# A change to a kernel

A Trainium2 kernel in raw Bass. Each change is traced through the code before it is run; then its result is given, and at the end why.

## The inputs

From the reference program:

~~~python
kernel_name = 'mk_sandwich_d1_jaxref_r4_fa1a62'
~~~

The reference program's inputs, by name, type and shape:

~~~text
L0_attn_x: float32 [32, 512, 256]
L0_attn_Wq: float32 [256, 256]
L0_attn_Wk: float32 [256, 256]
L0_attn_Wv: float32 [256, 256]
L0_attn_Wo: float32 [256, 256]
L0_attn_W_down_kv: float32 [256, 64]
L0_attn_W_up_k: float32 [64, 256]
L0_attn_W_up_v: float32 [64, 256]
L0_ffn_weight: float32 [256, 256]
~~~

## The kernel

This version passes the check below. Parts that the changes do not touch are left out, as marked.

~~~python
from contextlib import ExitStack
import math
import numpy as np
import concourse.bass as bass
from concourse import mybir
ALU = mybir.AluOpType
ACT = mybir.ActivationFunctionType
AX = mybir.AxisListType
F32 = mybir.dt.float32
F16 = mybir.dt.float16
BF16 = mybir.dt.bfloat16
I32 = mybir.dt.int32
P = 128
# ... lines 14 to 20 left out
class Batch:
    def __init__(self, loop, offset, buffers, half=None, back=None):
        self.loop, self.offset, self.buffers, self.half, self.back = loop, offset, buffers, half, back
        self.rows = slice(0, 4) if half is None else slice(2 * half, 2 * half + 2)
        self.columns = slice(128 * self.rows.start, 128 * self.rows.stop)
        self.tiles = range(self.rows.start, self.rows.stop)
        self.last_part = 1 if half is None else half
        self.number = buffers * loop + offset
        self.slot = offset % buffers
        self.turn = loop + offset // buffers
        self.loads = self.number + (2 if buffers == 1 else 0)
        self.made = self.number + (1 if buffers == 1 else 0)
    def other(self, distance):
        return Batch(self.loop, self.offset + distance, self.buffers)
    @property
    def done(self):
# ... lines 37 to 43 stand in the diff
    **dict.fromkeys(("xT", "lat", "q", "k", "v", "q_split", "k_split"), "pre"),
# ... lines 45 to 51 stand in the diff
STEPS = 32
TENSOR_STEPS = {
    1: [("z", 0, 0), ("z", 1, 0), ("pv_end", 3, 0)], 3: [("xT", 0, 0), ("pv_end", 3, 1)], 5: [("xT", 1, 0), ("pv_end", 3, 2)],
# ... lines 55 to 66 stand in the diff
    8: [("heads_end", 3)], 10: [("lat", 0), ("q_split", 0), ("z_moments",)],
    15: [("x1_low", 0), ("x1_low", 1), ("k_split", 0), ("den_invert",), ("k_split", 1)], 17: [("v", 0)],
    18: [("heads", 0), ("act_scales",)], 20: [("v", 1), ("x_stats",), ("x_moments",), ("q_split", 1)], 25: [("heads", 1)],
    26: [("quantize",)], 27: [("y", 0)], 28: [("y", 1), ("y_stats",), ("y_moments",), ("heads", 2)],
# ... lines 71 to 89 stand in the diff
    ("x1_moments", 2, None), ("z_stats", 3, None), ("den_invert", 1, None), ("z_moments", 3, None), ("x1_low", 2, None, 0),
    ("x1_low", 2, None, 1), ("act_scales", 2, None), ("quantize", 2, None), ("y", 1, None, 0), ("y_stats", 1, 0), ("y_moments", 1, 0),
    ("y", 1, None, 1), ("y_stats", 1, 1), ("x1_make", 1, 0), ("y_moments", 1, 1), ("z", 2, None, 0), ("x1_stats", 1, 0),
    ("x1_moments", 1, 0), ("z", 2, None, 1), ("x1_make", 1, 1), ("x1_stats", 1, 1), ("x1_moments", 1, 1), ("z_stats", 2, None),
    ("z_moments", 2, None), ("x1_low", 1, 0, 0), ("x1_low", 1, 1, 1), ("act_scales", 1, 0), ("act_scales", 1, 1), ("quantize", 1, 0),
    ("quantize", 1, 1), ("z", 1, None, 0), ("z_stats", 1, 0), ("z_moments", 1, 0), ("z", 1, None, 1), ("z_stats", 1, 1),
    ("z_moments", 1, 1),
]
POOL_CLOSING = [
    ("x1_apply", 2, None), ("rstd4", 3, None), ("add_out", 3, None), ("heads_normalize", 1, 0), ("heads_normalize", 1, 1),
    ("rstd2", 1, 0), ("rstd2", 1, 1), ("x1_apply", 1, 0), ("x1_apply", 1, 1), ("rstd4", 2, None), ("add_out", 2, None), ("rstd4", 1, 0),
    ("rstd4", 1, 1), ("add_out", 1, 0), ("add_out", 1, 1),
# ... lines 102 to 108 stand in the diff
    table, age = {}, [0, 0, 0]
    for n, (stage, part, _) in enumerate(ORDER_ALL, 1):
        if (stage, part) in table:
            continue
        if stage in ("k", "v"):
# ... lines 114 to 117 left out
            table[stage, part] = age.index(min(age))
            age[table[stage, part]] = n
    return table
BANK = bank_table()
# ... lines 122 to 128 stand in the diff
CLOSING_BANKS = 7
CLOSING_BANK = closing_banks()
# ... lines 131 to 137 stand in the diff
OFF_UNITS = (
    ((0, RISE, 1, 3, 0), (1, FALL, 0, 1, 384)),
    ((1, RISE, 2, 2, 0), (2, FALL, 0, 2, 256)),
    ((2, RISE, 3, 1, 0), (3, FALL, 0, 3, 128)),
# ... lines 142 to 161 left out
):
    B, S, D = x.shape
    LAT = W_down.shape[1]
    H = 16
    HD = D // H
    DC = D // P
    T = S // P
# ... lines 169 to 178 left out
    with ExitStack() as ctx:
        def sb(name, shape, dt=F32):
            return ctx.enter_context(nc.sbuf_tensor(name, shape, dt))
        def sem(name):
# ... lines 183 to 185 left out
        misc_ps = ctx.enter_context(nc.psum_tensor("misc_ps", [P, 3, S], F32))
        def tokens(bank):
            return whole(bank).rearrange("p (t n) -> p t n", t=2)
        def whole(bank):
            return misc_ps[:, bank, :] if bank < 3 else scores_ps[:, bank - 3, :]
# ... lines 191 to 198 stand in the diff
            at = (tile - ver) * P
            return ver, slice(at, at + tiles * P)
        wq = sb("wq", [P, DC, D])
# ... lines 202 to 207 left out
        ident_bf = sb("ident_bf", [P, P], BF16)
# ... lines 209 to 215 left out
        zero = sb("zero", [P, 1])
# ... lines 217 to 221 left out
        xT = sb("xT", [P, DC, S])
# ... lines 223 to 245 left out
        q_int = x1_hl[:, 0].rearrange("p c n -> p (c n)").bitcast(BF16).rearrange("p (t n) -> p t n", t=T)
        q_intT = x1_hl[:, 1].rearrange("p c n -> p (c n)").bitcast(BF16).rearrange("p (c n) -> p c n", c=DC)
# ... lines 248 to 253 left out
                      var_eps=sb(f"ln{n}_var_eps", [P, T]), root=sb(f"ln{n}_root", [P, T]), rstd=sb(f"ln{n}_rstd", [P, T]),
                      neg_mean=sb(f"ln{n}_neg_mean", [P, T]), shift=sb(f"ln{n}_shift", [P, T]))
              for n in (1, 2, 3, 4)}
# ... lines 257 to 262 stand in the diff
        q_full, q_head = q_flat[:, 0:DC * S].rearrange("p (c n) -> p c n", c=DC), q_flat[:, DC * S:(DC + 1) * S]
        k_full, k_head = k_flat[:, 0:DC * S].rearrange("p (c n) -> p c n", c=DC), k_flat[:, DC * S:(DC + 1) * S]
        row_max = absmax
# ... lines 266 to 284 left out
        tern_o = weight_in(q_int)
# ... lines 286 to 298 left out
        first_loaded, second_loaded, rest_loaded, constants = map(sem, ("first_loaded", "second_loaded", "rest_loaded", "constants"))
        ffn_loaded = sem("ffn_loaded")
        setup_dve, setup_pe, setup_act = map(sem, ("setup_dve", "setup_pe", "setup_act"))
        x_loaded = sem("x_loaded")
        res_loaded, out_stored = sem("res_loaded"), sem("out_stored")
        ln_stats, ln_moments, ln_eps_added, ln_rstd, ln_ready = (
            {n: sem(f"ln{n}_{what}") for n in ln} for what in ("stats_done", "moments_done", "eps_added", "rstd_done", "ready"))
        in_psum = {s: sem(f"{s}_in_psum") for s in PARTS}
        taken = {s: sem(f"{s}_taken") for s in PARTS}
        def part_count(stage, b, part):
# ... lines 309 to 314 stand in the diff
            "z_var_scaled", "z_rstd", "z_shift", "square_ready", "ws_steps", "g_max_raw"))
        den_ready, heads_compacted = sem("den_ready"), sem("heads_compacted")
        q_stored, k_stored = [sem("q_stored0"), sem("q_stored1")], [sem("k_stored0"), sem("k_stored1")]
        rep_spread = [sem("rep_spread0"), sem("rep_spread1")]
        scores_ready, diag_decayed, off_probs, diag_probs, pv_done, heads_taken = map(sem, (
            "scores_ready", "diag_decayed", "off_probs", "diag_probs", "pv_done", "heads_taken"))
        den_gathered, den_inverted, den_returned, den_spread_done, heads_ready = map(sem, (
            "den_gathered", "den_inverted", "den_returned", "den_spread_done", "heads_ready"))
        g_copied, g_scored, g_clamped, g_decayed, g_max, g_probs, g_turned, g_probsT, g_pv, g_taken = map(sem, (
# ... lines 324 to 337 left out
        def run_pipeline(eng, iteration, enter_loop=None):
            def one(i):
                iteration(0, i, {group: 0 <= i + distance < B for group, distance in DISTANCE_OF.items()})
# ... lines 341 to 343 left out
            with eng.Fori(0, (B - 6) // 2) as loop:
# ... lines 345 to 348 left out
            for i in range(B - 2, B):
                one(i)
        def closing(back, half=None):
            return Batch(0, B - back, 2, half, back)
        @block.sync
        def _(sp):
# ... lines 355 to 369 left out
            for dst, src in first:
                sp.dma_start(dst, src).then_inc(first_loaded, 16)
            sp.wait_ge(first_loaded, 16 * FIRST)
            for dst, src in second:
                sp.dma_start(dst, src).then_inc(second_loaded, 16)
            for dst, src in rest:
                sp.dma_start(dst, src).then_inc(rest_loaded, 16)
            def gather_den(b, heads_done, opened=0):
                sp.wait_ge(heads_done, opened + count(HQ, b, HQ))
                for g in range(4):
                    row = W32 * g + HD
                    sp.dma_start(den_dram[0, :, g], heads[row:row + 1, :, :]).then_inc(den_gathered, 16)
            def pack_den(b):
                sp.wait_ge(den_gathered, count(64, b, 64))
                packed = den_dram[0].rearrange("a g (s c) -> (a g s) c", s=8)
                sp.dma_start(den_packed[:], packed).then_inc(den_ready, 16)
            def compact(b, half, heads_done, opened=0):
                sp.wait_ge(heads_done, opened + count(HQ, b, 2 * (half + 1)))
                for g in range(4):
                    row = 64 * half + HD * g
                    sp.dma_start(heads_c[row:row + HD], heads[W32 * g:W32 * g + HD, 2 * half:2 * half + 2, :])\
                        .then_inc(heads_compacted, 16)
            def return_den(b):
                sp.wait_ge(den_inverted, b.number + 1)
                packed = den_dram[1].rearrange("a g (s c) -> (a g s) c", s=8)
                sp.dma_start(packed, den_inv[:]).then_inc(den_returned, 16)
            def spread_den(b):
                sp.wait_ge(den_returned, count(16, b, 16))
                for half in range(2):
                    for g in range(4):
                        row = 64 * half + HD * g
                        src = den_dram[1, 2 * half:2 * half + 2, g].unsqueeze(0).to_broadcast([HD, 2, S])
                        sp.dma_start(den_spread[row:row + HD], src).then_inc(den_spread_done, 16)
# ... lines 403 to 408 stand in the diff
            def store_k(b, c):
                sp.wait_ge(split_done, count(len(SPLITS), b, SPLITS.index(("k", c)) + 1))
                sp.dma_start(k_dram[c], k_hl[:, c]).then_inc(k_stored[c], 16)
            def spread(b, c):
                scored = STEPS * (c + 1) // 2
                if not (isinstance(b.number, int) and b.number == 0):
                    sp.wait_ge(scores_ready, count(STEPS, b.other(-1), scored))
                sp.wait_ge(q_stored[c], 16 * (b.number + 1))
# ... lines 417 to 419 left out
                for again in range(2):
                    sp.dma_start(q_rep[again:P:2, mine].rearrange("p a v n -> p a (v n)"), q_rows).then_inc(rep_spread[c], 16)
                sp.wait_ge(k_stored[c], 16 * (b.number + 1))
# ... lines 423 to 429 stand in the diff
                b = Batch(loop, offset, 2)
                for group, step, *part in SYNC_STEPS:
                    if present[group]:
                        if step == "compact" and part[0] == 0 and present["a"]:
                            sp.wait_ge(in_psum["y"], part_count("y", b.other(-1), 1))
                        steps[step](b.other(DISTANCE_OF[group]), *part)
            def opening_batch(b):
                store_q(b, 0)
                store_k(b, 0)
                spread(b, 0)
                store_k(b, 1)
                store_q(b, 1)
            opening_batch(Batch(0, 0, 2))
            def fast_path():
                run_pipeline(sp, iteration)
# ... lines 445 to 450 stand in the diff
                    sp.wait_ge(k_stored[c], 16)
                with sp.Fori(0, B) as i:
                    b = Batch(i, 0, 1)
                    gather_den(b, g_taken, OPEN)
                    compact(b, 0, g_taken, OPEN)
                    compact(b, 1, g_taken, OPEN)
# ... lines 457 to 464 stand in the diff
            mm = nc.tensor.matmul
            holder = [None] * CLOSING_BANKS
            def await_taken(stage, part, b):
                opened = OPEN if stage == "z" else 0
                if not (isinstance(b.number, int) and b.number < 0):
                    pe.wait_ge(taken[stage], opened + part_count(stage, b, part))
            def claim(stage, part, b, bank=None):
                bank = bank_of(stage, part, b) if bank is None else bank
                if holder[bank] is not None and holder[bank] != (stage, part, b):
                    await_taken(*holder[bank])
                holder[bank] = (stage, part, b)
                return bank
            def xT_stage(b, part, piece):
                pe.wait_ge(xn_ready, b.loads + 1)
                bank = claim("xT", part, b)
                for t in range(T):
                    ins = nc.tensor.transpose(misc_ps[:, bank, t * P:(t + 1) * P], xn[:, t, part * P:(part + 1) * P], ident[:])
                ins.then_inc(in_psum["xT"], 1)
            def lat_stage(b, part, piece):
                bank = claim("lat", part, b)
                pe.wait_ge(taken["xT"], part_count("xT", b, 1))
                for c in range(DC):
                    for half in range(2):
                        ins = mm(misc_ps[LAT * half:LAT * (half + 1), bank, 0:S // 2], w_lat[:, c, :],
                                 xT[:, c, half * S // 2:(half + 1) * S // 2], start=(c == 0), stop=(c == DC - 1))
                ins.then_inc(in_psum["lat"], 1)
            def q_stage(b, part, piece):
                if piece == 0:
                    claim("q", part, b)
                    pe.wait_ge(taken["xT"], part_count("xT", b, 1))
                ins = mm(misc_ps[:, BANK["q", part], :], wq[:, piece, part * P:(part + 1) * P], xT[:, piece, :],
                         start=(piece == 0), stop=(piece == DC - 1))
                if piece == DC - 1:
                    ins.then_inc(in_psum["q"], 1)
            def k_stage(b, part, piece):
                bank = claim("k", part, b)
                claim("k", part, b, bank + 1)
                pe.wait_ge(taken["lat"], part_count("lat", b, 0))
                for half in range(2):
                    rows = slice(LAT * half, LAT * (half + 1))
                    ins = mm(misc_ps[:, bank + half, (1 - half) * S // 2:(2 - half) * S // 2], w_up_k[rows, part * P:(part + 1) * P],
                             latT[rows, :], start=True, stop=True)
                ins.then_inc(in_psum["k"], 1)
            def v_stage(b, part, piece):
                bank = claim("v", 0, b)
                claim("v", 1, b, bank + 1)
                pe.wait_ge(taken["lat"], part_count("lat", b, 0))
                for n in range(2):
                    for half in range(2):
                        rows = slice(LAT * half, LAT * (half + 1))
                        ins = mm(tokens(bank + half)[:, n, :], latT[rows, n * P:(n + 1) * P], w_up_v[rows, :], start=True, stop=True)
                        if n == 1:
                            ins.then_inc(in_psum["v"], 1)
            def y_stage(b, part, piece):
                if piece == 0:
                    pe.wait_ge(heads_ready, b.done)
                    claim("y", part, b)
                t = 2 * part + piece
                for c in range(DC):
                    ins = mm(tokens(bank_of("y", part, b))[:, piece, :], heads_c[:, c, t * P:(t + 1) * P], wo[:, c, :],
                             start=(c == 0), stop=(c == DC - 1))
                if piece == 1:
                    ins.then_inc(in_psum["y"], 1)
            def x1T_stage(b, part, piece):
                pe.wait_ge(x1n_ready, b.done)
                bank = claim("x1T", part, b)
                if b.half is not None:
                    for t in b.tiles:
                        for c in range(DC):
                            ins = nc.tensor.transpose(tokens(bank)[:, c, (t % 2) * P:(t % 2 + 1) * P], x1n[:, t, c * P:(c + 1) * P], ident[:])
                    ins.then_inc(in_psum["x1T"], 1)
                    return
                for t in range(T):
                    ins = nc.tensor.transpose(whole(bank)[:, t * P:(t + 1) * P], x1n[:, t, part * P:(part + 1) * P], ident[:])
                ins.then_inc(in_psum["x1T"], 1)
            def xh_stage(b, part, piece):
                bank = claim("xh", part, b)
                pe.wait_ge(taken["x1T"], part_count("x1T", b, b.last_part))
                for n in range(2):
                    t = 2 * part + n
                    for c in range(DC):
                        for hl in range(2):
# ... lines 547 to 562 stand in the diff
                        ins = mm(tokens(bank)[:, n, :], q_intT[:, c, t * P:(t + 1) * P], ternary[:, c, :],
                                 start=(c == 0), stop=(c == DC - 1))
                ins.then_inc(in_psum["z"], 1)
            def emptied(b, h):
# ... lines 567 to 571 left out
            def scores(b, h, first):
# ... lines 573 to 582 left out
                for kt, kv, qv, qt, n, at in blocks:
                    for par in range(2):
                        rows = slice(64 * par, 64 * par + 64)
                        kv_, k_cols = columns(kv, kt)
                        qv_, q_cols = columns(qv, qt, n)
                        ins = mm(scores_ps[:, place + par, at:at + n * P], k_rep[rows, pair, kv_, k_cols],
                                 q_rep[rows, pair, qv_, q_cols], start=True, stop=True)
                ins.then_inc(scores_ready, 1)
            def pv(b, quad, kt):
                if kt == 0:
                    pe.wait_ge(diag_probs, count(HQ, b, quad + 1))
                    if quad == 0:
                        pe.wait_ge(taken["v"], part_count("v", b, 1))
                    if not (isinstance(b.number, int) and b.number == 0 and quad == 0):
                        pe.wait_ge(heads_taken, count(HQ, b, quad))
                for g in range(4):
                    at = (4 * quad + g) * VDIM
                    ins = mm(heads_ps[W32 * g:W32 * (g + 1), :], v_sb[:, b.slot, kt, at:at + W32],
# ... lines 601 to 607 stand in the diff
                for h in range(STEPS):
                    if own:
                        if h == 0:
                            pe.wait_ge(rep_spread[0], 16 * SPREADS * (b.number + 1))
                        if h == STEPS // 2:
                            pe.wait_ge(rep_spread[1], 16 * SPREADS * (b.number + 1))
                        scores(b, h, not post_a)
                    for stage, part, piece in TENSOR_STEPS.get(h, []):
                        if present[GROUP[stage]]:
                            stages[stage](b.other(DISTANCE[stage]), part, piece)
            def enter_loop(loop, b):
                for held in holder[:3]:
                    await_taken(*held)
                for stage, part, _ in ORDER_ALL:
                    before = b.other(DISTANCE[stage] - 1)
                    holder[BANK[stage, part]] = (stage, part, before)
                    if stage == "k":
                        holder[BANK[stage, part] + 1] = (stage, part, before)
                    if stage == "v":
                        holder[BANK[stage, part] + 1] = (stage, 1, before)
# ... lines 628 to 654 left out
            def turn_ternary():
                pe.wait_ge(rest_loaded, 16 * REST)
                pe.wait_ge(setup_dve, 3)
                for oc in range(DC):
                    for ic in range(DC):
                        nc.tensor.transpose(scores_ps[:, 0, :].bitcast(BF16).rearrange("p (c n) -> p c n", c=DC)[:, ic, oc * P:(oc + 1) * P],
                                            tern_o[:, oc, ic * P:(ic + 1) * P], ident_bf[:])
# ... lines 662 to 664 left out
            def opening_batch(b):
# ... lines 666 to 670 left out
                for piece in range(2):
                    q_stage(b, 0, piece)
# ... lines 673 to 680 left out
                for piece in range(2):
                    q_stage(b, 1, piece)
# ... lines 683 to 685 left out
            def fast_path():
                run_pipeline(pe, iteration, enter_loop)
                for stage, back, half, part, piece in TENSOR_CLOSING:
                    stages[stage](closing(back, half), part, piece)
            def general_path():
                for stage, parts in PARTS.items():
                    if GROUP[stage] == "pre":
                        pe.wait_ge(taken[stage], parts)
                with pe.Fori(0, B) as i:
                    b = Batch(i, 0, 1)
                    pe.wait_ge(taken["z"], OPEN + 2 * b.number)
                    holder[:] = [None] * CLOSING_BANKS
                    for stage, part, piece in GENERAL_ORDER["before"]:
                        stages[stage](b, part, piece)
# ... lines 700 to 720 left out
                    for stage, part, piece in GENERAL_ORDER["after"]:
                        stages[stage](b, part, piece)
            both_paths(pe, fast_path, general_path)
        @block.scalar
        def _(act):
            def x1T_take(b, part):
                act.wait_ge(in_psum["x1T"], part_count("x1T", b, part))
                if b.half is not None:
                    nc.scalar.activation(x1_hl[:, 0, :, b.columns], tokens(bank_of("x1T", part, b)), ACT.Copy).then_inc(x1_high, 1)
                    return
                nc.scalar.activation(x1_hl[:, 0, part, :], whole(bank_of("x1T", part, b)), ACT.Copy).then_inc(x1_high, 1)
            def load_x(b, part):
                if not (isinstance(b.number, int) and b.number == 0):
                    act.wait_ge(xn_ready, b.number)
                nc.scalar.dma_start(x_in[:], x_tok[b.number]).then_inc(x_loaded, 16)
            def load_res(b, part):
                if not (isinstance(b.number, int) and b.number == 0):
                    act.wait_ge(x1_ready, b.number)
                nc.scalar.dma_start(x_res[:], x_tok[b.number]).then_inc(res_loaded, 16)
            def round_x(b, t):
                if t == b.rows.start:
                    act.wait_ge(inv_ready, b.done)
                    if b.buffers == 2 and not (isinstance(b.number, int) and b.number == 0):
                        act.wait_ge(ffn_normed, b.number)
                ins = nc.scalar.activation(ffn[:, t, :], tokens(bank_of("xh", t // 2, b))[:, t % 2, :], ACT.Identity, bias=magic[:],
# ... lines 746 to 755 stand in the diff
                act.wait_ge(scores_ready, count(STEPS, b, h + 1))
                if two == 0 and unit == 1 and not (first and quad < 2):
                    act.wait_ge(pv_done, count(SLOTS, b, T * (quad - 1)))
# ... lines 759 to 767 left out
            def iteration(loop, offset, present):
                b = Batch(loop, offset, 2)
                own, post_a = present["own"], present["a"]
                for h in range(STEPS):
                    for stage, part in SCALAR_STEPS.get(h, []):
                        if present[GROUP[stage]]:
                            takes[stage](b.other(DISTANCE[stage]), part)
                    if own and h % 4:
                        off_exp(b, h, not post_a)
                    if own and h % 8 == 7:
                        diag_exp(b, h // 8)
            def opening_batch(b):
                load_x(b, 0)
# ... lines 781 to 785 left out
                load_x(b.other(1), 0)
# ... lines 787 to 791 left out
            def fast_path():
                run_pipeline(act, iteration)
                for stage, back, half, part in SCALAR_CLOSING:
                    takes[stage](closing(back, half), part)
            def general_path():
                with act.Fori(0, B) as i:
                    b = Batch(i, 0, 1)
                    act.wait_ge(out_stored, OPEN + 16 * b.number)
                    act.wait_ge(rep_spread[0], 16 * SPREADS)
                    act.wait_ge(xn_ready, b.loads)
                    nc.scalar.dma_start(x_in[:], x_tok[b.number]).then_inc(x_loaded, 16)
                    nc.scalar.dma_start(x_res[:], x_tok[b.number]).then_inc(res_loaded, 16)
                    for stage, part, piece in GENERAL_ORDER["before"]:
                        if piece == 0 and stage == "q":
                            act.wait_ge(in_psum["q"], part_count("q", b, part))
                            nc.scalar.activation(q_full[:, part, :], misc_ps[:, BANK["q", part], :], ACT.Copy, scale=1.0 / 16)\
                                .then_inc(taken["q"], 1)
                        elif piece == 0 and stage == "k":
                            act.wait_ge(in_psum["k"], part_count("k", b, part))
                            nc.scalar.activation(k_full[:, part, :], k_tokens(part), ACT.Copy).then_inc(taken["k"], 1)
                    with act.Fori(0, HQ) as a:
                        quad = HQ * i + a
                        for g in range(4):
                            head = 4 * quad + g
                            act.wait_ge(g_max, head + 1)
                            for t in range(T):
                                ins = nc.scalar.activation(gen_probs[:, t, :], raw[:, t, :], ACT.Exp,
                                                           bias=neg_max[:, t:t + 1], scale=16 * K_GAIN)
# ... lines 820 to 826 stand in the diff
        @block.gpsimd
        def _(pool):
            pool.wait_ge(constants, 1)
            def rstd(n, b):
                m = ln[n]
                done = b.loads + 1 if n == 1 else b.done
                rows, width = b.rows, b.rows.stop - b.rows.start
                mean, var = m["moments"][:, rows, 0], m["moments"][:, rows, 1]
                pool.wait_ge(ln_moments[n], done)
                nc.gpsimd.tensor_tensor(m["neg_mean"][:, rows], zero[:].to_broadcast([P, width]), mean, ALU.subtract)
                if n == 4:
                    nc.gpsimd.tensor_tensor(m["var"][:, rows], var, xscale_sq[:, rows], ALU.mult).then_inc(z_var_scaled, 1)
                    pool.wait_ge(z_var_scaled, done)
                nc.gpsimd.tensor_tensor(m["var_eps"][:, rows], m["var"][:, rows] if n == 4 else var, eps[:, rows], ALU.add).then_inc(ln_eps_added[n], 1)
                pool.wait_ge(ln_eps_added[n], done)
                root = (m["root"] if n == 4 else m["rstd"])[:, rows]
                nc.gpsimd.tensor_tensor(root, m["var_eps"][:, rows], minus_half[:, rows], ALU.pow).then_inc(ln_rstd[n], 1)
                pool.wait_ge(ln_rstd[n], done)
                if n == 1 and not (isinstance(b.number, int) and b.number == 0):
                    pool.wait_ge(taken["xT"], part_count("xT", b.other(-1), 1))
                if n == 4:
                    nc.gpsimd.tensor_tensor(m["rstd"][:, rows], root, xscale[:, rows], ALU.mult).then_inc(z_rstd, 1)
                    pool.wait_ge(z_rstd, done)
                    nc.gpsimd.tensor_tensor(m["var_eps"][:, rows], m["neg_mean"][:, rows], m["rstd"][:, rows], ALU.mult).then_inc(z_shift, 1)
                    pool.wait_ge(z_shift, done)
                    nc.gpsimd.tensor_tensor(m["shift"][:, rows], m["var_eps"][:, rows], y_shift[:, b.slot, rows], ALU.add).then_inc(ln_ready[n], 1)
                else:
                    shift = y_shift[:, b.slot, rows] if n == 2 else m["shift"][:, rows]
                    nc.gpsimd.tensor_tensor(shift, m["neg_mean"][:, rows], m["rstd"][:, rows], ALU.mult).then_inc(ln_ready[n], 1)
# ... lines 856 to 862 left out
            def x1_apply(b):
                m = ln[3]
                rstd(3, b)
                for t in b.tiles:
# ... lines 867 to 875 left out
            def heads_normalize(b):
                pool.wait_ge(heads_compacted, count(128, b, 128))
                pool.wait_ge(den_spread_done, count(128, b, 128))
                nc.gpsimd.tensor_tensor(heads_c[:, :, b.columns], heads_c[:, :, b.columns], den_spread[:, :, b.columns], ALU.mult).then_inc(heads_ready, 1)
            def add_out(b):
                m = ln[4]
                pool.wait_ge(ln_ready[4], b.done)
                if not (isinstance(b.number, int) and b.number == 0):
                    pool.wait_ge(out_stored, OPEN + count(16, b, 0))
                nc.gpsimd.tensor_tensor(gate[:], zero[:], zero[:], ALU.add)
                for t in b.tiles:
# ... lines 887 to 889 left out
                pool.wait_ge(ffn_normed, b.done)
                nc.gpsimd.tensor_tensor(out_sb[:, b.rows], out_sb[:, b.rows], x1[:, b.slot, b.rows], ALU.add).then_inc(out_ready, 1)
            steps = {"rstd2": lambda b: rstd(2, b), "rstd4": lambda b: rstd(4, b), "heads_normalize": heads_normalize, "add_out": add_out,
                     "x_apply": x_apply, "x1_apply": x1_apply}
            def iteration(loop, offset, present):
                b = Batch(loop, offset, 2)
                for step in POOL_STEPS:
                    if isinstance(step, tuple):
                        if present["pre"]:
                            split(b.other(1), *step)
                    elif present[GROUP[step]]:
                        steps[step](b.other(DISTANCE[step]))
# ... lines 902 to 908 left out
            def fast_path():
                run_pipeline(pool, iteration)
                for step, back, half in POOL_CLOSING:
                    steps[step](closing(back, half))
            def general_path():
                with pool.Fori(0, B) as i:
                    b = Batch(i, 0, 1)
                    for step in ("x_apply", "heads_normalize", "rstd2", "x1_apply", "rstd4", "add_out"):
                        steps[step](b)
            both_paths(pool, fast_path, general_path)
        @block.vector
        def _(dve):
# ... lines 921 to 925 left out
            v.memset(zero[:], 0.0)
            v.memset(eps[:], EPS).then_inc(constants, 1)
            for n, opened in enumerate((out_stored, taken["z"], g_pv, g_taken)):
# ... lines 929 to 934 left out
            def ln_moments_of(n, b):
                dve.wait_ge(ln_stats[n], b.loads + 1 if n == 1 else b.done)
# ... lines 937 to 945 left out
            def xT_take(b, part):
                dve.wait_ge(in_psum["xT"], part_count("xT", b, part))
                v.tensor_copy(xT[:, part, :], misc_ps[:, BANK["xT", part], :]).then_inc(taken["xT"], 1)
            def lat_take(b, part):
                dve.wait_ge(in_psum["lat"], part_count("lat", b, 0))
                v.tensor_copy(latT[:], misc_ps[:, BANK["lat", part], 0:S // 2]).then_inc(taken["lat"], 1)
            def v_take(b, part):
                dve.wait_ge(in_psum["v"], part_count("v", b, part))
# ... lines 954 to 957 left out
                ins.then_inc(taken["v"], 1)
            def y_take(b, part):
                dve.wait_ge(in_psum["y"], part_count("y", b, part))
                v.tensor_copy(y_sb[:, 2 * part:2 * part + 2, :], tokens(bank_of("y", part, b))).then_inc(taken["y"], 1)
# ... lines 962 to 967 left out
            def weigh(b, name, part):
                at = SPLITS.index((name, part))
                dve.wait_ge(in_psum[name], part_count(name, b, part))
                if not (isinstance(b.number, int) and b.number == 0 and at < 2):
                    dve.wait_ge(split_done, count(len(SPLITS), b, at - 1))
                bank = misc_ps[:, BANK["q", part], :] if name == "q" else k_tokens(part)
# ... lines 974 to 977 left out
                ins.then_inc(taken[name], 1)
                dve.wait_ge(taken[name], part_count(name, b, part))
                if not (isinstance(b.number, int) and b.number == 0):
                    dve.wait_ge(rep_spread[part], 16 * SPREADS * b.number)
# ... lines 982 to 986 left out
            def y_stats(b):
                dve.wait_ge(taken["y"], part_count("y", b, b.last_part))
# ... lines 989 to 991 left out
            def x1_make(b):
                dve.wait_ge(ln_ready[2], b.done)
                dve.wait_ge(res_loaded, count(16, b, 16))
                if b.buffers == 2 and not (isinstance(b.number, int) and b.number < 2):
                    dve.wait_ge(out_ready, b.number - 1)
# ... lines 997 to 1000 left out
            def x1_stats(b):
                dve.wait_ge(x1_ready, b.done)
# ... lines 1003 to 1005 left out
            def x1_low(b, part):
                dve.wait_ge(x1_high, part_count("x1T", b, part))
                if b.half is not None:
                    v.tensor_tensor(x1_hl[:, 1, :, b.columns], tokens(bank_of("x1T", part, b)), x1_hl[:, 0, :, b.columns], ALU.subtract)\
                        .then_inc(taken["x1T"], 1)
                    return
                v.tensor_tensor(x1_hl[:, 1, part, :], whole(bank_of("x1T", part, b)), x1_hl[:, 0, part, :], ALU.subtract)\
                    .then_inc(taken["x1T"], 1)
            def act_scales(b):
                for part in range(2) if b.half is None else (b.half,):
                    dve.wait_ge(in_psum["xh"], part_count("xh", b, part))
                    ins = v.tensor_reduce(absmax[:, 2 * part:2 * part + 2], tokens(bank_of("xh", part, b)), AX.X, ALU.max,
                                          apply_absolute_value=True)
                ins.then_inc(absmax_ready, 1)
                dve.wait_ge(absmax_ready, b.done)
                if not (isinstance(b.number, int) and b.number == 0):
                    dve.wait_ge(ln_ready[4], b.number)
                v.tensor_scalar(xscale[:, b.rows], absmax[:, b.rows], 1.0 / QMAX, float(np.float32(SCALE_FLOOR) * np.float32(1.0 / QMAX)), ALU.mult, ALU.max)\
                    .then_inc(xscale_ready, 1)
                dve.wait_ge(xscale_ready, b.done)
                v.reciprocal(xscale_inv[:, b.rows], xscale[:, b.rows]).then_inc(inv_ready, 1)
                v.tensor_tensor(xscale_sq[:, b.rows], xscale[:, b.rows], xscale[:, b.rows], ALU.mult).then_inc(square_ready, 1)
            def quantize(b):
                dve.wait_ge(taken["xh"], part_count("xh", b, b.last_part))
                v.tensor_scalar(q_int[:, b.rows], ffn[:, b.rows], MAGIC, QMAX, ALU.subtract, ALU.min).then_inc(qint_ready, 1)
            def z_take(b, part):
                dve.wait_ge(in_psum["z"], part_count("z", b, part))
                v.tensor_tensor(ffn[:, 2 * part:2 * part + 2, :], tokens(bank_of("z", part, b)), wscale_rows[:].unsqueeze(1).to_broadcast([P, 2, D]),
                                ALU.mult).then_inc(taken["z"], 1)
            def z_stats(b):
                dve.wait_ge(taken["z"], OPEN + part_count("z", b, b.last_part))
# ... lines 1037 to 1039 left out
            steps = {"x_stats": x_stats, "x_moments": x_moments, "xT": xT_take, "lat": lat_take, "v": v_take, "y": y_take,
# ... lines 1041 to 1052 left out
            def iteration(loop, offset, present):
                b = Batch(loop, offset, 2)
                own, post_a = present["own"], present["a"]
# ... lines 1056 to 1142 left out
            def general_path():
                with dve.Fori(0, B) as i:
# ... lines 1145 to 1152 left out
                    with dve.Fori(0, HQ) as a:
                        quad = HQ * i + a
                        chunk = a // 2
                        dve.wait_ge(taken["v"], part_count("v", b, 1))
# ... lines 1157 to 1230 left out
~~~

## The check

Each version is built for the chip and then run in the instruction-level simulator with its race detector on. The run must end, and the outputs must be finite and agree with the reference within bounds. A version can fail by a data race, a semaphore race, a deadlock, NaN or inf, wrong values, a read of memory that it has not written, or a refusal by the build. The simulator fills memory that was never written with NaN and refuses most reads of bytes that still belong to an earlier tile.

## Change 1, to the kernel above

~~~diff
--- before.py
+++ after.py
@@ -37,7 +37,7 @@
         return self.number + 2 if self.half == 1 else self.number + 1
 def count(per_batch, batch, done):
     return per_batch * batch.number + done
-PARTS = {"xT": 2, "x1T": 2, "lat": 1, "xh": 2, "q": 2, "k": 2, "qintT": 1, "y": 2, "z": 2, "v": 2}
+PARTS = {"xT": 2, "x1T": 2, "lat": 1, "xh": 2, "q": 2, "k": 2, "y": 2, "z": 2, "v": 2}
 DISTANCE_OF = {"load": 2, "pre": 1, "own": 0, "a": -1, "b": -2, "c": -3}
 GROUP = {
     **dict.fromkeys(("load_x", "x_stats", "x_moments", "x_apply"), "load"),
@@ -45,7 +45,7 @@
     **dict.fromkeys(("heads", "pv"), "own"),
     **dict.fromkeys(("pv_end", "heads_end", "load_res", "den_invert", "heads_normalize", "y", "y_stats", "y_moments", "rstd2"), "a"),
     **dict.fromkeys(("x1_make", "x1_stats", "x1_moments", "rstd3", "x1_apply", "x1T", "x1_low", "xh", "act_scales",
-                     "round_x", "quantize", "qintT"), "b"),
+                     "round_x", "quantize", "turn_q"), "b"),
     **dict.fromkeys(("z", "z_stats", "z_moments", "rstd4", "add_out"), "c"),
 }
 DISTANCE = {stage: DISTANCE_OF[group] for stage, group in GROUP.items()}
@@ -55,12 +55,12 @@
     7: [("pv_end", 3, 3), ("lat", 0, 0)], 9: [("q", 0, 0), ("q", 0, 1)], 11: [("pv", 0, 0), ("x1T", 0, 0)],
     13: [("x1T", 1, 0), ("pv", 0, 1)], 15: [("k", 0, 0), ("pv", 0, 2), ("k", 1, 0), ("pv", 0, 3)], 17: [("v", 0, 0), ("xh", 0, 0)],
     19: [("xh", 1, 0), ("pv", 1, 0)], 21: [("pv", 1, 1), ("pv", 1, 2)], 23: [("q", 1, 0), ("q", 1, 1), ("pv", 1, 3)],
-    25: [("y", 0, 0), ("y", 0, 1)], 27: [("pv", 2, 0), ("qintT", 0, 0)], 29: [("y", 1, 0), ("y", 1, 1)],
+    25: [("y", 0, 0), ("y", 0, 1)], 27: [("pv", 2, 0)], 29: [("y", 1, 0), ("y", 1, 1)],
     31: [("pv", 2, 1), ("pv", 2, 2), ("pv", 2, 3)],
 }
 SCALAR_STEPS = {
     4: [("load_res", 0)], 12: [("x1T", 0)], 14: [("x1T", 1)], 15: [("load_x", 0)], 21: [("round_x", 0)],
-    22: [("round_x", 1), ("round_x", 2), ("round_x", 3)], 30: [("qintT", 0)],
+    22: [("round_x", 1), ("round_x", 2), ("round_x", 3)],
 }
 VECTOR_STEPS = {
     1: [("z", 0), ("z", 1), ("x1_make",)], 2: [("xT", 0)], 5: [("x1_stats",), ("xT", 1), ("x1_moments",), ("z_stats",)],
@@ -71,19 +71,19 @@
 }
 POOL_STEPS = ["x1_apply", ("q", 0), "rstd4", "add_out", ("k", 0), "heads_normalize", ("k", 1), "x_apply", ("q", 1), "rstd2"]
 SYNC_STEPS = [("own", "spread", 1), ("a", "gather_den"), ("a", "pack_den"), ("pre", "store_q", 0), ("a", "compact", 1),
-              ("a", "return_den"), ("a", "spread_den"), ("pre", "store_k", 0), ("pre", "spread", 0), ("own", "compact", 0),
+              ("a", "return_den"), ("a", "spread_den"), ("pre", "store_k", 0), ("pre", "spread", 0), ("b", "turn_q"), ("own", "compact", 0),
               ("pre", "store_q", 1), ("pre", "store_k", 1), ("c", "store_out")]
 TENSOR_CLOSING = [
     ("z", 3, None, 0, 0), ("pv_end", 1, None, 3, 0), ("pv_end", 1, None, 3, 1), ("pv_end", 1, None, 3, 2), ("pv_end", 1, None, 3, 3),
     ("z", 3, None, 1, 0), ("x1T", 2, None, 0, 0), ("x1T", 2, None, 1, 0), ("xh", 2, None, 0, 0), ("xh", 2, None, 1, 0),
-    ("y", 1, 0, 0, 0), ("y", 1, 0, 0, 1), ("y", 1, 1, 1, 0), ("y", 1, 1, 1, 1), ("qintT", 2, None, 0, 0), ("z", 2, None, 0, 0),
-    ("z", 2, None, 1, 0), ("x1T", 1, 0, 0, 0), ("x1T", 1, 1, 1, 0), ("xh", 1, 0, 0, 0), ("xh", 1, 1, 1, 0), ("qintT", 1, 0, 0, 0),
-    ("z", 1, 0, 0, 0), ("qintT", 1, 1, 0, 0), ("z", 1, 1, 1, 0),
+    ("y", 1, 0, 0, 0), ("y", 1, 0, 0, 1), ("y", 1, 1, 1, 0), ("y", 1, 1, 1, 1), ("z", 2, None, 0, 0),
+    ("z", 2, None, 1, 0), ("x1T", 1, 0, 0, 0), ("x1T", 1, 1, 1, 0), ("xh", 1, 0, 0, 0), ("xh", 1, 1, 1, 0),
+    ("z", 1, 0, 0, 0), ("z", 1, 1, 1, 0),
 ]
 SCALAR_CLOSING = [
     ("x1T", 2, None, 0), ("load_res", 1, None, 0), ("x1T", 2, None, 1), ("round_x", 2, None, 0), ("round_x", 2, None, 1),
-    ("round_x", 2, None, 2), ("round_x", 2, None, 3), ("qintT", 2, None, 0), ("x1T", 1, 0, 0), ("x1T", 1, 1, 1), ("round_x", 1, 0, 0),
-    ("round_x", 1, 0, 1), ("round_x", 1, 1, 2), ("round_x", 1, 1, 3), ("qintT", 1, 0, 0), ("qintT", 1, 1, 0),
+    ("round_x", 2, None, 2), ("round_x", 2, None, 3), ("x1T", 1, 0, 0), ("x1T", 1, 1, 1), ("round_x", 1, 0, 0),
+    ("round_x", 1, 0, 1), ("round_x", 1, 1, 2), ("round_x", 1, 1, 3),
 ]
 VECTOR_CLOSING = [
     ("z", 3, None, 0), ("heads_end", 1, None, 3), ("x1_make", 2, None), ("z", 3, None, 1), ("x1_stats", 2, None),
@@ -102,7 +102,7 @@
 ]
 SYNC_CLOSING = [
     ("gather_den", 1, None), ("pack_den", 1, None), ("return_den", 1, None), ("compact", 1, None, 1), ("spread_den", 1, None),
-    ("store_out", 3, None), ("store_out", 2, None), ("store_out", 1, 0), ("store_out", 1, 1),
+    ("store_out", 3, None), ("turn_q", 2, None), ("turn_q", 1, 0), ("turn_q", 1, 1), ("store_out", 2, None), ("store_out", 1, 0), ("store_out", 1, 1),
 ]
 ORDER_ALL = [step for h in sorted(TENSOR_STEPS) for step in TENSOR_STEPS[h] if step[0] in PARTS]
 def bank_table():
@@ -122,7 +122,7 @@
 def closing_banks():
     table = {}
     for stage, back, half, part, _ in TENSOR_CLOSING:
-        key = stage, (half or 0) if stage == "qintT" else part, back
+        key = stage, part, back
         if stage in PARTS and key not in table:
             table[key] = len(table) % CLOSING_BANKS
     return table
@@ -131,7 +131,7 @@
 def bank_of(stage, part, b):
     return BANK[stage, part] if b.back is None else CLOSING_BANK[stage, part, b.back]
 GENERAL_ORDER = {when: [step for name in names for step in ORDER_ALL if step[0] == name]
-                 for when, names in (("before", ("xT", "lat", "q", "k", "v")), ("after", ("y", "x1T", "xh", "qintT", "z")))}
+                 for when, names in (("before", ("xT", "lat", "q", "k", "v")), ("after", ("y", "x1T", "xh", "z")))}
 RATE = 0.01 * 0.01
 RISE, FALL = 0, 1
 EDGE = 384
@@ -191,8 +191,6 @@
         def k_tokens(part):
             at = BANK["k", part] * S + S // 2
             return misc_ps[:].rearrange("p a n -> p (a n)")[:, at:at + S]
-        def turned_bf16(bank):
-            return whole(bank).bitcast(BF16).rearrange("p (c n) -> p c n", c=DC)
         def decay_of(tile):
             return decay[:, (T - 1 - tile) * P:(T - 1 - tile) * P + S]
         def columns(ver, tile, tiles=1):
@@ -257,6 +255,7 @@
         q_dram = nc.dram_tensor("q_scratch", [DC, P, 2, SPAN], F16, kind="Internal").ap()
         k_dram = nc.dram_tensor("k_scratch", [DC, P, 2, SPAN], F16, kind="Internal").ap()
         den_dram = nc.dram_tensor("den_scratch", [2, 4, HQ, S], F32, kind="Internal").ap()
+        gate_dram = nc.dram_tensor("gate_scratch", [B + 1, 1, 1], F32, kind="Internal").ap()
         SPREADS = 6
         q_flat = q_rep[:].rearrange("p a v n -> p (a v n)").bitcast(F32)
         k_flat = k_rep[:].rearrange("p a v n -> p (a v n)").bitcast(F32)
@@ -309,6 +308,7 @@
             return PARTS[stage] * (b.made if GROUP[stage] == "pre" else b.number) + part + 1
         xn_ready, high_done, split_done, x1_high, x1_ready, x1n_ready = map(sem, (
             "xn_ready", "high_done", "split_done", "x1_high", "x1_ready", "x1n_ready"))
+        q_turned, gated = map(sem, ("q_turned", "gated"))
         absmax_ready, xscale_ready, inv_ready, qint_ready, ffn_normed, out_ready = map(sem, (
             "absmax_ready", "xscale_ready", "inv_ready", "qint_ready", "ffn_normed", "out_ready"))
         z_var_scaled, z_rstd, z_shift, square_ready, ws_steps, g_max_raw = map(sem, (
@@ -403,6 +403,14 @@
             def store_out(b):
                 sp.wait_ge(out_ready, b.done)
                 sp.dma_start(out_tok[b.number][:, b.rows], out_sb[:, b.rows]).then_inc(out_stored, 16)
+            def turn_q(b):
+                if b.half == 1:
+                    sp.wait_ge(q_turned, 16 * T * DC * b.number + 16 * DC * b.rows.start)
+                sp.wait_ge(qint_ready, b.done)
+                sp.dma_start(gate_dram[b.done - 1], zero[0:1, :]).then_inc(gated, 16)
+                for t in b.tiles:
+                    for c in range(DC):
+                        sp.dma_start_transpose(q_intT[:, c, t * P:(t + 1) * P], q_int[:, t, c * P:(c + 1) * P]).then_inc(q_turned, 16)
             def store_q(b, c):
                 sp.wait_ge(split_done, count(len(SPLITS), b, SPLITS.index(("q", c)) + 1))
                 sp.dma_start(q_dram[c], q_hl[:, c]).then_inc(q_stored[c], 16)
@@ -423,7 +431,7 @@
                 for again in range(2):
                     for hl in range(2):
                         sp.dma_start(k_rep[2 * again + hl:P:4, mine].rearrange("p a v n -> p a (v n)"), k_rows[hl]).then_inc(rep_spread[c], 16)
-            steps = {"spread": spread, "store_q": store_q, "store_k": store_k, "store_out": store_out, "pack_den": pack_den,
+            steps = {"spread": spread, "store_q": store_q, "store_k": store_k, "store_out": store_out, "turn_q": turn_q, "pack_den": pack_den,
                      "return_den": return_den, "spread_den": spread_den,
                      "gather_den": lambda b: gather_den(b, heads_taken), "compact": lambda b, half: compact(b, half, heads_taken)}
             def iteration(loop, offset, present):
@@ -445,6 +453,7 @@
                 for step, back, half, *part in SYNC_CLOSING:
                     steps[step](closing(back, half), *part)
                 sp.wait_ge(out_stored, OPEN + 16 * (B + 1))
+                sp.wait_ge(gated, 16 * (B + 1))
             def general_path():
                 for c in range(DC):
                     sp.wait_ge(q_stored[c], 16)
@@ -457,8 +466,10 @@
                     pack_den(b)
                     return_den(b)
                     spread_den(b)
+                    turn_q(b)
                     store_out(b)
                 sp.wait_ge(out_stored, OPEN + 16 * B)
+                sp.wait_ge(gated, 16 * B)
             both_paths(sp, fast_path, general_path)
         @block.tensor
         def _(pe):
@@ -547,16 +558,9 @@
                             ins = mm(tokens(bank)[:, n, :], x1_hl[:, hl, c, t * P:(t + 1) * P], hadamard[:, c, :],
                                      start=(c == 0 and hl == 0), stop=(c == DC - 1 and hl == 1))
                 ins.then_inc(in_psum["xh"], 1)
-            def qintT_stage(b, part, piece):
-                pe.wait_ge(qint_ready, b.done)
-                bank = claim("qintT", b.half or 0, b)
-                for t in b.tiles:
-                    for c in range(DC):
-                        ins = nc.tensor.transpose(turned_bf16(bank)[:, c, t * P:(t + 1) * P], q_int[:, t, c * P:(c + 1) * P], ident_bf[:])
-                ins.then_inc(in_psum["qintT"], 1)
             def z_stage(b, part, piece):
                 bank = claim("z", part, b)
-                pe.wait_ge(taken["qintT"], part_count("qintT", b, b.half or 0))
+                pe.wait_ge(q_turned, 16 * T * DC * b.number + 16 * DC * b.rows.stop)
                 for n in range(2):
                     t = 2 * part + n
                     for c in range(DC):
@@ -601,7 +605,7 @@
                              probs[:, quad % 2, g, kt, :], start=(kt == 0), stop=(kt == T - 1))
                 ins.then_inc(pv_done, 1)
             stages = {"xT": xT_stage, "lat": lat_stage, "q": q_stage, "k": k_stage, "v": v_stage, "y": y_stage,
-                      "x1T": x1T_stage, "xh": xh_stage, "qintT": qintT_stage, "z": z_stage, "pv": pv, "pv_end": pv}
+                      "x1T": x1T_stage, "xh": xh_stage, "z": z_stage, "pv": pv, "pv_end": pv}
             def iteration(loop, offset, present):
                 b = Batch(loop, offset, 2)
                 own, post_a = present["own"], present["a"]
@@ -746,10 +750,7 @@
                                            scale=xscale_inv[:, t:t + 1])
                 if t % 2:
                     ins.then_inc(taken["xh"], 1)
-            def qintT_take(b, part):
-                act.wait_ge(in_psum["qintT"], part_count("qintT", b, b.half or 0))
-                nc.scalar.activation(q_intT[:, :, b.columns], turned_bf16(bank_of("qintT", b.half or 0, b))[:, :, b.columns], ACT.Copy).then_inc(taken["qintT"], 1)
-            takes = {"round_x": round_x, "qintT": qintT_take, "x1T": x1T_take, "load_x": load_x, "load_res": load_res}
+            takes = {"round_x": round_x, "x1T": x1T_take, "load_x": load_x, "load_res": load_res}
             def off_exp(b, h, first):
                 pair, unit = divmod(h, 4)
                 quad, two = divmod(pair, 2)
@@ -820,7 +821,7 @@
                             ins.then_inc(g_probs, 1)
                         act.wait_ge(g_pv, OPEN + 4 * quad + 4)
                         nc.scalar.activation(heads[:, a, :], heads_ps[:], ACT.Copy).then_inc(g_taken, 1)
-                    for step, parts in (("x1T", 2), ("round_x", T), ("qintT", 1)):
+                    for step, parts in (("x1T", 2), ("round_x", T)):
                         for part in range(parts):
                             takes[step](b, part)
             both_paths(act, fast_path, general_path)
~~~

### Trace

1. Diff inventory.
- `PARTS` and `GROUP` drop `qintT`; `turn_q` joins group b.
- Tensor and scalar steps lose `qintT` at h=27 and h=30. `SYNC_STEPS` gains `("b", "turn_q")`, after spread 0 and before compact 0.
- The closing lists drop `qintT`. `SYNC_CLOSING` gains `turn_q` for batches B-2, B-1 half 0 and B-1 half 1. The closing bank key loses its special case, and `GENERAL_ORDER` drops the stage.
- `turned_bf16` goes. `gate_dram` [B+1,1,1] and semaphores `q_turned` and `gated` arrive.
- The new `turn_q` does one gate DMA and, for a full batch, T*DC transposing DMAs from `q_int` to `q_intT`. The fast and general ends wait on `gated`.
- PE `qintT_stage` goes and z waits on `q_turned`. ACT `qintT_take` goes.

2. Shapes. `tokens` splits a 512-column bank in two, so D=256, DC=2, S=512, T=4. Quantize pairs `q_int[:, rows]` with `ffn[:, rows]`, so `q_int` is [128,4,256] in 2-byte elements, exactly filling `x1_hl[:, 0]`. `q_intT` is [128,2,512] over `x1_hl[:, 1]`. Each transpose moves a 128×128 block: source `q_int[:, t, c*128:...]`, destination `q_intT[:, c, t*128:...]`. This is the mapping the PE transpose plus copy gave. Destination steps are 256 bytes.

3. Is the operand legal? The Trainium skill's DMA page asks for HWDGE, an SBUF destination, 2-byte data, partitions in multiples of 16 and 32-byte alignment. SP issues it, bf16, 128 partitions, steps of 256 B. The base address of `x1_hl` is not printed, but the skill's corruption case needs two transposing streams, and the printed code has only SP's. The spelling `dma_start_transpose` rests on the builder.

4. Counts on `q_turned`. Eight transposes give 128 per batch. z waits `16*T*DC*b.number + 16*DC*b.rows.stop`: batch 0 gives 128, batch 5 gives 768, the last batch's half 0 gives 128(B-1)+64, half 1 gives 128B. These equal the full sums issued by then, so no partial completion is relied upon within one batch or half.

5. Can half 1's early increments satisfy half 0's wait of 128(B-1)+64? `turn_q` for half 1 first waits `16*T*DC*b.number + 16*DC*b.rows.start`, also 128(B-1)+64, so its transposes start only when all of half 0's have landed. Closed.

6. Can batch n+1's transposes fill batch n's wait? They follow `qint_ready >= n+2`. Quantize(n+1) waits `taken["xh"]`, made by `round_x(n+1)`, which waits in turn for `ffn_normed >= n+1`. That count is batch n's normalization, behind z(n), which has passed its own wait. The general path has z(n) ahead of xh(n+1) on PE. No mixing.

7. Now the aliasing, since DMA reads `q_int` asynchronously. Who overwrites `x1_hl[:, 0]`? ACT `x1T_take(n+1)`, after `in_psum["x1T"]`. In pipeline iteration i, PE does z(i-3) at h=1 and x1T(i-2) at h=11. z(i-3) has waited for the full `q_turned`, so all reads of `q_int` are finished before x1T signals. In closing, z(2) precedes x1T(1,0) and x1T(1,1). `x1_low(n+1)` writing `x1_hl[:, 1]` follows that same x1T, behind z(n)'s reads of `q_intT`.

8. DMA writes into `q_intT` against xh reads of `x1_hl[:, 1]`: `turn_q(n)` follows quantize(n), which follows both round_x parts and so both xh groups. For halves, quantize(1,0) stands after act_scales(1,0) and act_scales(1,1) in `VECTOR_CLOSING`, and the latter waits for `in_psum["xh"]` part 1. Thus both half xh groups are over before half 0's transposes write. Quantize(1,1) writes `q_int` tiles 2 and 3 while half 0's DMAs read tiles 0 and 1: disjoint.

9. Gate DMA. Index `b.done - 1` runs 0..B-2 for full batches, B-1 for half 0 and B for half 1, within B+1 rows, each written once. Fast total is 16*(B+1), general 16*B, matching the final waits. Source `zero[0:1, :]` is written by a DVE memset ahead of `constants`; the wait on `qint_ready` comes from a DVE instruction whose chain passes through Pool work gated by `constants`. Its size [1,1] matches the destination.

10. Does the in-order SP queue deadlock in steady state? In iteration i, `turn_q(i-2)` waits for DVE h=26. Quantize there needs earlier scores, xh, round_x and Pool x1_apply. The SP steps after `turn_q` are compact(i,0), store_q(1), store_k(1), store_out(i-3). Compact 0 already waits for y part 1 at PE h=29, later than quantize, so placing `turn_q` before it delays nothing that quantize needs. `q_split 1` needs `rep_spread[1]` of the batch in flight, from spread 1 at the head of the list. y at h=25 needs compact 1 and spread_den, also earlier. z(i-2) comes in the next iteration.

11. Does closing deadlock? SP runs store_out(3), then turn_q(2), (1,0), (1,1), then store_out(2). Quantize(1) needs `ffn_normed >= B-1` from add_out(2), which waits for `out_stored` of 16(B-2) batches, closed by store_out(3). x1_make(1) needs `out_ready >= B-2`, from add_out(3). Only add_out(1,0) needs store_out(2), and it follows quantize. PE z(2) stands after y(1,*), as the removed stage did.

12. Banks. In `ORDER_ALL` the removed entry stood between y0 and y1, so only y1 can move. After the v pair, xh0, xh1, q1 and y0 take least-old banks, so y1 takes xh1's bank, with `claim` waiting `taken["xh"]` from ACT h=22, before PE h=29. `enter_loop` recomputes holders from the same table.
Closing assigns z3 0,1; x1T2 2,3; xh2 4,5; y 6,0; z2 1,2; x1T1 3,4; xh1 5,6; z1 0,1. First uses of banks 3 to 6 match the former order; each reuse calls `await_taken`. Lines 114 to 117 are left out, but the changed position comes after them.

13. Removed waits. ACT's `qintT` wait guarded only `q_intT`'s write, and `qint_ready` now guards that on SP. The next `round_x` is held by `ffn_normed` in the fast path and by program order through z in the general path.

14. Weighing. No fault emerges from the counts, orderings, indices or banks. The riskiest new access is the DMA's read of `q_int` against the next batch's ACT write, closed by z's wait on `q_turned` ahead of x1T in PE order. Remaining doubt lies in the builder's acceptance of the transposing DMA. The forecast is a pass.

Verdict before the run: it passes the check (chance of passing: 83 in 100).

### Result

The version passed the check. It also gave the right result on a Trainium2 chip.

## Why change 1 passed

A near version failed with a data race:

~~~text
RaceCondition: Single-core race (core 0)
WRITE(gate_scratch) without proper synchronization with prior op WRITE(gate_scratch) that updates gated to 512, but this WRITE only waited on gated >= 0. Both are SDMA packets (numbered per (queue, engine) ring, over the whole run, in the order their producers registered them): prior is packets on HWDGE queue of SP (qSPDynamicHW) engines 0 (#1541 on engine 0); current is packets on HWDGE queue of SP (qSPDynamicHW) engines 0 (#1546 on engine 0): same ring (engine 0), but no packet from #1541 up to (not including) #1546 carries DMB or WB, and a bit on the later packet itself orders nothing befor [cut]
[cut]
~~~

From that version to this one:

~~~diff
--- before.py
+++ after.py
@@ -256,5 +256,5 @@
         k_dram = nc.dram_tensor("k_scratch", [DC, P, 2, SPAN], F16, kind="Internal").ap()
         den_dram = nc.dram_tensor("den_scratch", [2, 4, HQ, S], F32, kind="Internal").ap()
-        gate_dram = nc.dram_tensor("gate_scratch", [1, 1], F32, kind="Internal").ap()
+        gate_dram = nc.dram_tensor("gate_scratch", [B + 1, 1, 1], F32, kind="Internal").ap()
         SPREADS = 6
         q_flat = q_rep[:].rearrange("p a v n -> p (a v n)").bitcast(F32)
@@ -405,6 +405,8 @@
                 sp.dma_start(out_tok[b.number][:, b.rows], out_sb[:, b.rows]).then_inc(out_stored, 16)
             def turn_q(b):
+                if b.half == 1:
+                    sp.wait_ge(q_turned, 16 * T * DC * b.number + 16 * DC * b.rows.start)
                 sp.wait_ge(qint_ready, b.done)
-                sp.dma_start(gate_dram[:], zero[0:1, :]).then_inc(gated, 16)
+                sp.dma_start(gate_dram[b.done - 1], zero[0:1, :]).then_inc(gated, 16)
                 for t in b.tiles:
                     for c in range(DC):
@@ -452,4 +454,5 @@
                     steps[step](closing(back, half), *part)
                 sp.wait_ge(out_stored, OPEN + 16 * (B + 1))
+                sp.wait_ge(gated, 16 * (B + 1))
             def general_path():
                 for c in range(DC):
@@ -467,4 +470,5 @@
                     store_out(b)
                 sp.wait_ge(out_stored, OPEN + 16 * B)
+                sp.wait_ge(gated, 16 * B)
             both_paths(sp, fast_path, general_path)
         @block.tensor
~~~

The easiest break is between the two half batches of the last batch. `quantize` of half 1 needs nothing from half 0's transposes, so `qint_ready` alone lets SP issue half 1's gate DMA while half 0's may be in flight.

The near version had one shared destination, `gate_dram[:]`, and no `q_turned` wait in `turn_q`. Its message names two writes of `gate_scratch` on the same SP ring, the later having waited only on `gated >= 0`. The earlier brings `gated` to 512, the 32nd gate. Likely the pair is half 0 and half 1: half 0 issues one gate and four transposes, and the packet numbers differ by 5 on engine 0.

Two lines now prevent it. `gate_dram[b.done - 1]` gives half 0 row B-1 and half 1 row B, so no element is written twice. `sp.wait_ge(q_turned, 16 * T * DC * b.number + 16 * DC * b.rows.start)` holds half 1 until 128(B-1)+64, all of half 0's transposes. The same wait stops half 1's increments from helping z of half 0 over its own 128(B-1)+64; the message does not show that hazard, and it is not run.

The rule is in the Trainium skill's DMA page: one queue or engine does not order two DMAs; the full completion count does. For batch reuse, z waits for `q_turned` before PE issues the next x1T, which protects `q_int`.

The trace in hindsight. The forecast was right. Steps 5 and 9 decided it: the half 1 wait, and gate rows "each written once".

Step 11 has two false phrases. "out_stored of 16(B-2) batches" should be a count of OPEN + 16(B-2), that is B-2 batches. "Only add_out(1,0) needs store_out(2)" omits add_out(1,1), whose `count(16, b, 0)` is also 16(B-1). Neither changes the outcome. Step 13's "guarded only `q_intT`'s write" is also too narrow: the removed ACT wait on `in_psum["qintT"]` guarded ACT's read of the PSUM bank as well, a read that the change removes.

Step 12's steady-state bank for y1 rested partly on left-out lines, step 6 and step 11 on unprinted increments of `ffn_normed`, and step 3 on the builder's acceptance. The result settles that the transposing DMA builds and gives right values on the chip.

To carry over. When a PE transpose is replaced by DMAs, check that every helper DMA's destination is either distinct or waited for, and that a split batch's second half cannot raise the semaphore the first half's reader waits on before all of the first half's transposes have landed.
